# A change to a kernel

A Trainium2 kernel in raw Bass for eight cores. Each change is traced through the code before it is run; then its result is given, and at the end why.

## The inputs

From the reference program:

~~~python
kernel_name = 'mk_recurrent_d2_jaxref_1024_f71ae9'
~~~

The reference program's inputs, by name, type and shape, before any split over the cores:

~~~text
L0_attn_x: float32 [8, 2048, 1024]
L0_attn_Wz: float32 [1024, 1024]
L0_attn_bz: float32 [1024]
L0_attn_Wh: float32 [1024, 1024]
L0_attn_bh: float32 [1024]
L0_ffn_w_gate: int32 [3072, 1024]
L0_ffn_w_up: int32 [3072, 1024]
L0_ffn_w_down: int32 [1024, 3072]
L1_attn_W_qkv: float32 [3072, 1024]
L1_ffn_W_r: float32 [1024, 1024]
L1_ffn_W_k: float32 [1024, 1024]
L1_ffn_W_v: float32 [1024, 1024]
L1_ffn_mu_r: float32 [1024]
L1_ffn_mu_k: float32 [1024]
~~~

## The kernel

This version passes the check below. Parts that the changes do not touch are left out, as marked.

~~~python
import collections
import contextlib
import numpy as np
import ml_dtypes
import concourse.bass as bass
import concourse.mybir as mybir
from concourse.bass_utils import run_bass_kernel_spmd
F32 = mybir.dt.float32
BF16 = mybir.dt.bfloat16
I32 = mybir.dt.int32
AF = mybir.ActivationFunctionType
ALU = mybir.AluOpType
AX = mybir.AxisListType
D, T, H = 1024, 2048, 3072
HT = 1024
SP = 512
NC8, NM, NT = 8, 24, 16
QSCALE = float(D) ** -0.5
FSCALE = 1.0 / (127.0 * 127.0)
EPS_LN = 1e-5
EPS_A = 1e-8
XN = 0
HB = XN + 16384
X1 = HB + 24576
XRK = X1 + 16384
TMP = XRK + 16384
WR = TMP + 8192
ZZ = WR + 8192
ST = ZZ + 10240
SQ = ST + 2048
COLS = SQ + 2048
KACT, WQ, WK = HB, HB + 8192, HB + 16384
PT0, PB = HB, HB + 16384
XRH, XKH = (XRK, X1), (XRK + 8192, X1 + 8192)
WD = ZZ
HS = ZZ + 6144
GG = HS + 2048
MD, ACCX, ACCQ = ST, HS, ST
AQK = ZZ
class Sem:
    def __init__(self, h, name):
        self.h, self.name, self.n = h, name, 0
class Line:
    def __init__(self, eng, sem=None, own=False):
        self.eng, self.sem, self.own, self.seen = eng, sem, own, {}
    def after(self, *toks):
        if self.own:
            toks += ((self.sem, self.sem.n),)
        for t in toks:
            if t is not None and t[1] > self.seen.get(t[0].name, 0):
                self.eng.wait_ge(t[0].h, t[1])
                self.seen[t[0].name] = t[1]
    def did(self, ins):
        ins.then_inc(self.sem.h, 1)
        self.sem.n += 1
        return (self.sem, self.sem.n)
def build_program():
    nc = bass.Bass("TRN2", target_bir_lowering=False)
    te, ve, se = nc.tensor, nc.vector, nc.scalar
    def din(name, shape, dt):
        return nc.dram_tensor(name, shape, dt, kind="ExternalInput").ap()
# ... lines 62 to 65 left out
    cb = din("cb", [128, 32], F32)
    wg = din("wg", [NM, 128, D], I32)
# ... lines 68 to 75 left out
    onesd = din("onesd", [128, 128], BF16)
    identd = din("identd", [128, 128], BF16)
    out = nc.dram_tensor("out", [D, T], F32, kind="ExternalOutput").ap()
    x1s = nc.dram_tensor("x1s", [NC8, 128, T], F32, kind="Internal").ap()
    gs = nc.dram_tensor("gs", [NC8, 128, T], BF16, kind="Internal").ap()
    es = contextlib.ExitStack()
    S = es.enter_context(nc.sbuf_tensor("S", [128, COLS], BF16))
    ones = es.enter_context(nc.sbuf_tensor("ones", [128, 128], BF16))
    ident = es.enter_context(nc.sbuf_tensor("ident", [128, 128], BF16))
    CB = es.enter_context(nc.sbuf_tensor("CB", [128, 64], F32))
    BN = es.enter_context(nc.sbuf_tensor("BN", [128, 16 * 12], F32))
    MV = es.enter_context(nc.sbuf_tensor("MV", [128, 64], F32))
    DG = es.enter_context(nc.sbuf_tensor("DG", [128, 256], BF16))
    PS = es.enter_context(nc.psum_tensor("PS", [128, 4096], F32))
    def bf(col, n):
        return S[:, col:col + n]
    def fp(col, n):
        return S[:, col:col + 2 * n].bitcast(F32)
    def sem(name):
        return Sem(es.enter_context(nc.semaphore(name)), name)
    def sems(name, n):
        return [sem(f"{name}{i}") for i in range(n)]
    DGB = DG[:, 0:8]
    PE, DVE, ACT = Line(te, sem("s_pe")), Line(ve, sem("s_dve"), True), Line(se, sem("s_act"), True)
    POOL, SYN = Line(nc.gpsimd, sem("s_pool"), True), Line(nc.sync)
    def dma(line, dst, src, s):
        line.eng.dma_start(dst, src).then_inc(s.h, 16)
        s.n += 16
        return (s, s.n)
    def dma_t(dst, src, s):
        SYN.eng.dma_start_transpose(dst, src).then_inc(s.h, 16)
        s.n += 16
        return (s, s.n)
    bank_free = [None] * 8
    ring = collections.deque(range(8))
    def bank():
        b = ring[0]
        ring.rotate(-1)
        PE.after(bank_free[b])
        return b
    def ps(b, n=512):
        return PS[:, b * 512:b * 512 + n]
    def psb(b):
        return PS[:, b * 512:(b + 1) * 512].bitcast(BF16)
    def mms(dst, pairs):
        n = len(pairs)
        for i, (l, r) in enumerate(pairs):
            ins = te.matmul(dst, l, r, start=(i == 0), stop=(i == n - 1))
        return PE.did(ins)
    def mul(o, a, b):
        return DVE.did(ve.tensor_mul(o, a, b))
    def chunks(ap, c):
        return ap.rearrange("p (c j) -> p c j", c=c)
    wseq = []
    w_sem = sems("s_w", 8)
    w_free = [None] * 8
    w_tok = []
    def w_load():
        k = len(w_tok)
        if k < len(wseq):
            POOL.after(w_free[k % 8])
            w_tok.append(dma(POOL, bf(WR + (k % 8) * 1024, 1024), wseq[k], w_sem[k % 8]))
    def w_done(k, tok):
        w_free[k % 8] = tok
        w_load()
    def w_tile(k, c):
        return S[:, WR + (k % 8) * 1024 + c * 128:WR + (k % 8) * 1024 + (c + 1) * 128]
    for h in range(2):
        for m in range(NM):
# ... lines 145 to 155 left out
    def d_load():
        k = len(d_tok)
        if k < 16:
            POOL.after(d_free[k % 2])
            d_tok.append(dma(POOL, bf(WD + (k % 2) * 3072, 3072), wd[k % 8], d_sem[k % 2]))
    with es:
        c_sem, i_sem = sem("s_c"), sem("s_i")
        xk_sem = sems("s_xk", 8)
        NBZ, BH, MUR, MUK, EPS = 32, 8, 16, 24, 40
        def x_tile(i):
            return fp(X1 + (i % 8) * 2048, 1024)
        xk_tok = []
        def xk_load(i):
            xk_tok.append(dma(SYN, x_tile(i), xk[i * 128:(i + 1) * 128, :], xk_sem[i % 8]))
        xk_load(0)
        i_tok = dma(SYN, ident[:], identd, i_sem)
        for i in range(1, 4):
            xk_load(i)
        eps_tok = DVE.did(ve.memset(CB[:, EPS:EPS + 1], EPS_LN))
        POOL.did(nc.gpsimd.memset(MV[:, 56:60], -0.5))
        ACT.after(eps_tok)
        ACT.did(se.activation(CB[:, EPS + 1:EPS + 2], CB[:, EPS:EPS + 1], AF.Silu))
        PE.after(i_tok)
        ln0_tok = {}
        xn_tok = {}
        xnb_free = [None] * 4
        xfree = {}
        nb_tok, tr_tok = {}, {}
        def ln0_stats(i):
            DVE.after(xk_tok[i])
            x = x_tile(i)
            b = BN[:, i * 12:i * 12 + 12]
            DVE.did(ve.bn_stats(b[:, 0:6], x[:, 0:512]))
            t = DVE.did(ve.bn_stats(b[:, 6:12], x[:, 512:1024]))
            DVE.after(t)
            ln0_tok[i] = DVE.did(ve.bn_aggr(MV[:, i * 2:i * 2 + 2], b))
        def ln0_rstd(i, n=1):
            var = MV[:, i * 2:(i + n) * 2].rearrange("p (t k) -> p t k", k=2)[:, :, 1:2]
            rs, half = [MV[:, o:o + n].rearrange("p (t k) -> p t k", k=1) for o in (32 + i, 56)]
            POOL.after(ln0_tok[i + n - 1])
            t = POOL.did(nc.gpsimd.tensor_scalar(rs, var, EPS_LN, None, ALU.add))
            POOL.after(t)
            t = POOL.did(nc.gpsimd.tensor_tensor(rs, rs, half, ALU.pow))
            for q in range(i, i + n):
                ln0_tok[q] = t
            if n == 1:
                POOL.after(t)
                nb_tok[i] = POOL.did(nc.gpsimd.tensor_scalar(MV[:, 48 + i:49 + i], MV[:, i * 2:i * 2 + 1],
                                                             MV[:, 32 + i:33 + i], -1.0, ALU.mult, ALU.mult))
        def ln0_norm(i, act=False):
            xb = bf(XRK + (i % 4) * 1024, 1024)
            mean, rstd, nb = MV[:, i * 2:i * 2 + 1], MV[:, 32 + i:33 + i], MV[:, 48 + i:49 + i]
            if act:
                ACT.after(nb_tok[i], xnb_free[i % 4])
                t = ACT.did(se.activation(xb, x_tile(i), AF.Identity, scale=rstd, bias=nb))
            else:
                DVE.after(ln0_tok[i], xnb_free[i % 4])
                t = DVE.did(ve.tensor_scalar(xb, x_tile(i), mean, rstd, ALU.subtract, ALU.mult))
            ln0_tok[i] = t
            xfree[i] = t
        def ln0_transpose(i, dve=False, copy=True):
            xb = bf(XRK + (i % 4) * 1024, 1024)
            PE.after(ln0_tok[i])
            b = bank()
            for c in range(NC8):
                ins = te.transpose(psb(b)[:, c * 128:(c + 1) * 128], xb[:, c * 128:(c + 1) * 128], ident[:])
            t = PE.did(ins)
            xnb_free[i % 4] = t
            tr_tok[i] = (b, t)
            if copy:
                ln0_copy(i, dve)
        def ln0_copy(i, dve=False):
            b, t = tr_tok[i]
            h, off = i // 8, (i % 8) * 128
            dst = chunks(bf(XN + h * 8192, 8192), 8)[:, :, off:off + 128]
            if dve:
                DVE.after(t)
                t = DVE.did(ve.tensor_copy(dst, chunks(psb(b), 8)))
            else:
                ACT.after(t)
                t = ACT.did(se.activation(dst, chunks(psb(b), 8), AF.Identity))
            bank_free[b] = t
            xn_tok[i] = t
        def w_pair():
            w_load()
            w_load()
        def keep_warm(n):
            for _ in range(n):
                te.matmul(PS[:, 7 * 512:7 * 512 + 128], ident[:], ident[:], start=True, stop=True)
        ln0_stats(0)
        ln0_rstd(0)
        POOL.after(xk_tok[1])
        w_pair()
        ln0_norm(0, True)
        ln0_transpose(0)
        keep_warm(16)
        ln0_stats(1)
        ln0_rstd(1)
        SYN.after(ln0_tok[1])
        xk_load(4)
        xk_load(5)
        w_pair()
        ln0_norm(1, True)
        ln0_transpose(1, True, False)
        keep_warm(8)
        ln0_stats(2)
        ln0_rstd(2)
        SYN.after(ln0_tok[2])
        xk_load(6)
        xk_load(7)
        c_tok = dma(SYN, CB[:, 0:32], cb, c_sem)
        c_tok = dma(SYN, ones[:], onesd, c_sem)
        ln0_norm(2, True)
        ln0_transpose(2)
        ln0_stats(3)
        ln0_rstd(3)
        w_pair()
        ln0_copy(1, True)
        ln0_norm(3)
        ln0_transpose(3, True)
        keep_warm(10)
        ln0_stats(4)
        ln0_rstd(4)
        ln0_norm(4, True)
        ln0_stats(5)
        ln0_rstd(5)
        w_pair()
        def span1_a():
            ln0_norm(5, True)
            ln0_stats(6)
            ln0_rstd(6)
        def span1_b():
            ln0_transpose(5)
            ln0_norm(6, True)
            ln0_stats(7)
            ln0_rstd(7)
        early0 = [span1_a, span1_b, lambda: ln0_norm(7), lambda: None]
        early0_mid = [None, lambda: ln0_transpose(4), lambda: ln0_transpose(6), lambda: ln0_transpose(7, True)]
        late0 = collections.deque()
        for i in range(8, NT, 4):
            late0.append(lambda i=i: [ln0_stats(q) for q in range(i, i + 4)])
            late0.append(lambda i=i: (ln0_rstd(i, 4), [ln0_norm(q) for q in range(i, i + 4)]))
            late0.append(lambda: None)
            late0.append(lambda i=i: [ln0_transpose(q) for q in range(i, i + 2)])
            late0.append(lambda i=i: [ln0_transpose(q) for q in range(i + 2, i + 4)])
        hs_free = collections.deque([None] * 4)
        hs_slot = collections.deque(range(4))
        h_tok = {}
        def xn_span(h, c, s):
            return S[:, XN + h * 8192 + c * 1024 + s * 512:XN + h * 8192 + c * 1024 + (s + 1) * 512]
        def gate_up(h, m, s, k, mid=None):
            PE.after(w_tok[k])
            bg = bank()
            mm = mms(ps(bg), [(w_tile(k, c), xn_span(h, c, s)) for c in range(NC8)])
            q = hs_slot[0]
            hs_slot.rotate(-1)
            sil = bf(HS + q * 512, 512)
            ACT.after(mm, hs_free.popleft())
            at = ACT.did(se.activation(sil, ps(bg), AF.Silu, scale=1.0 / 127.0))
            bank_free[bg] = at
            if mid:
                mid()
            PE.after(w_tok[k + 1])
            bu = bank()
            mm = mms(ps(bu), [(w_tile(k + 1, c), xn_span(h, c, s)) for c in range(NC8)])
            DVE.after(mm, at)
            vt = mul(bf(HB + m * 1024 + s * 512, 512), sil, ps(bu))
            bank_free[bu] = vt
            hs_free.append(vt)
            h_tok[m, s] = vt
            return mm
        x1_sem = sems("s_x1", 8)
        xs_sem = sems("s_xs", 8)
        x_tok, xs_tok, x1_tok = {}, {}, {}
        g_free = [None, None]
        mix_free = [None, None]
        scan_tok = {}
        CAR = 48
        def x_load(h, e):
            x_tok[h, e] = dma(SYN, fp(X1 + e * 2048, 1024), xt[e * 128:(e + 1) * 128, h * HT:(h + 1) * HT], x1_sem[e])
        acc_tok = {}
        sq_free = [None]
        HILO = [TMP + i * 1024 for i in range(4)]
        def stat_chunk(h, e):
            accx, accq, sq = fp(ACCX, 1024), fp(ACCQ, 1024), fp(SQ, 1024)
            xe = fp(X1 + e * 2048, 1024)
            ACT.after(x1_tok[h, e], sq_free[0])
            if e == 0:
                DVE.after()
                ACT.after((DVE.sem, DVE.sem.n))
                acc_tok[h] = ACT.did(se.activation(accq, xe, AF.Square))
                return
            t = ACT.did(se.activation(sq, xe, AF.Square))
            DVE.after()
            DVE.did(ve.tensor_add(accx, fp(X1, 1024) if e == 1 else accx, xe))
            DVE.after(t, acc_tok[h])
            sq_free[0] = acc_tok[h] = DVE.did(ve.tensor_add(accq, accq, sq))
            if e < 6:
                return
            for i, a in enumerate((accx, accq)):
                DVE.after(mix_free[0])
                t = DVE.did(ve.tensor_copy(bf(HILO[2 * i], 1024), a))
                DVE.after(t)
                acc_tok[h] = DVE.did(ve.tensor_sub(bf(HILO[2 * i + 1], 1024), a, bf(HILO[2 * i], 1024)))
        def down_mix(h, e, kd, k):
            gslot = GG + (e % 2) * 1024
            PE.after(d_tok[kd])
            gt = None
            for s in range(2):
                b = bank()
                if e == 0:
                    PE.after(h_tok[NM - 1, s])
                mm = mms(ps(b), [(S[:, WD + (kd % 2) * 3072 + m * 128:WD + (kd % 2) * 3072 + (m + 1) * 128],
                                  bf(HB + m * 1024 + s * 512, 512)) for m in range(NM)])
                ACT.after(mm, g_free[e % 2])
                gt = ACT.did(se.activation(bf(gslot + s * 512, 512), ps(b), AF.Silu, scale=FSCALE))
                bank_free[b] = gt
            d_free[kd % 2] = mm
            d_load()
            if e:
                stat_chunk(h, e - 1)
            av = fp(TMP + (e % 2) * 4096, 1024)
            zv = fp(TMP + (e % 2) * 4096 + 2048, 1024)
            PE.after(w_tok[k], w_tok[k + 1])
            for s in range(2):
                c0 = slice(s * 512, (s + 1) * 512)
                b = bank()
                mm = mms(ps(b), [(w_tile(k, c), xn_span(h, c, s)) for c in range(NC8)])
                ACT.after(mm, mix_free[e % 2])
                at = ACT.did(se.activation(av[:, c0], ps(b), AF.Tanh, scale=0.5, bias=CB[:, NBZ + e:NBZ + e + 1]))
                bank_free[b] = at
                b = bank()
                mm = mms(ps(b), [(w_tile(k + 1, c), xn_span(h, c, s)) for c in range(NC8)])
                DVE.after(at)
                zt = DVE.did(ve.tensor_scalar(zv[:, c0], av[:, c0], 0.5, 0.5, ALU.mult, ALU.add))
                DVE.after(zt, mm)
                bt = DVE.did(ve.scalar_tensor_tensor(zv[:, c0], ps(b), CB[:, BH + e:BH + e + 1], zv[:, c0],
                                                     ALU.add, ALU.mult))
                bank_free[b] = bt
            w_done(k, mm)
            w_done(k + 1, mm)
            t = DVE.did(ve.tensor_scalar(av, av, -0.5, 0.5 + EPS_A, ALU.mult, ALU.add))
            DVE.after(t, bt, scan_tok.get(e))
            init = 0.0 if h == 0 else CB[:, CAR + e:CAR + e + 1]
            t = DVE.did(ve.tensor_tensor_scan(zv, av, zv, init, ALU.mult, ALU.add))
            DVE.after(t)
            if h == 0:
                scan_tok[e] = DVE.did(ve.tensor_copy(CB[:, CAR + e:CAR + e + 1], zv[:, 1023:1024]))
            DVE.after(gt)
            t = mul(zv, zv, bf(gslot, 1024))
            g_free[e % 2] = t
            DVE.after(t, x_tok[h, e])
            x1v = fp(X1 + e * 2048, 1024)
            t = DVE.did(ve.tensor_add(x1v, zv, x1v))
            mix_free[e % 2] = t
            x1_tok[h, e] = t
            SYN.after(t)
            xs_tok[h, e] = dma(SYN, x1s[e, :, h * HT:(h + 1) * HT], x1v, xs_sem[e])
            return mm
        xn1_tok = {}
        xrk_tok = {}
        def ln1_steps(h, xn_ready):
            XR, XK = XRH[h], XKH[h]
            st = {}
            xb, sq = bf(SQ, 1024), bf(SQ + 1024, 1024)
            stats = [(fp(ST, 512), fp(ST + 1024, 512)), (fp(SQ, 512), fp(SQ + 1024, 512))]
            def cast():
                xe = fp(X1 + 7 * 2048, 1024)
                DVE.after(x1_tok[h, 7], acc_tok[h])
                st["xb"] = DVE.did(ve.tensor_copy(xb, xe))
                ACT.after(x1_tok[h, 7], sq_free[0])
                st["sq"] = ACT.did(se.activation(sq, xe, AF.Square))
            def sums():
                for s in range(2):
                    c = slice(s * 512, (s + 1) * 512)
                    hl = [bf(o, 1024)[:, c] for o in HILO]
                    PE.after(acc_tok[h], st["xb"])
                    b = bank()
                    st["mx", s] = (b, mms(ps(b), [(ones[:], r) for r in (hl[0], hl[1], xb[:, c])]))
                    PE.after(st["sq"])
                    b = bank()
                    st["mq", s] = (b, mms(ps(b), [(ones[:], r) for r in (hl[2], hl[3], sq[:, c])]))
            def stat():
                tok = [None, None]
                for s in range(2):
                    mub, rstd = stats[s]
                    (bx, mx), (bq, mq) = st["mx", s], st["mq", s]
                    DVE.after(mx, st["mq", 1][1])
                    t = DVE.did(ve.tensor_scalar(mub, ps(bx), 1.0 / D, None, ALU.mult))
                    bank_free[bx] = t
                    DVE.after(t)
                    t = mul(rstd, mub, mub)
                    DVE.after(t, mq)
                    tok[s] = DVE.did(ve.scalar_tensor_tensor(rstd, ps(bq), 1.0 / D, rstd, ALU.mult, ALU.subtract))
                    bank_free[bq] = tok[s]
                for f, kw in ((AF.Ln, dict(bias=CB[:, EPS:EPS + 1])), (AF.Exp, dict(scale=-0.5))):
                    for s in range(2):
                        ACT.after(tok[s])
                        tok[s] = ACT.did(se.activation(stats[s][1], stats[s][1], f, **kw))
                st["rstd"] = tok
            def affine(q, s):
                mub, rstd = stats[s]
                xq = chunks(fp(X1 + q * 8192, 4096), 4)[:, :, s * 512:(s + 1) * 512]
                tq = chunks(fp(TMP + q * 4096, 2048), 4)
                mb = bass.broadcast_tensor_aps(xq, mub.rearrange("p (c j) -> p c j", c=1))[1]
                rb = bass.broadcast_tensor_aps(xq, rstd.rearrange("p (c j) -> p c j", c=1))[1]
                dst = chunks(bf(XN + h * 8192 + q * 4096, 4096), 4)[:, :, s * 512:(s + 1) * 512]
                DVE.after(st["mq", 1][1])
                t = DVE.did(ve.tensor_sub(tq, xq, mb))
                DVE.after(t, st["rstd"][s], xn_ready)
                xn1_tok[h, s] = mul(dst, tq, rb)
            steps = [lambda: None, cast, lambda: (sums(), stat())]
            for s in range(2):
                for q in range(2):
                    steps.append(lambda q=q, s=s: affine(q, s))
            def edge():
                xf = chunks(bf(XN + h * 8192, 8192), 8)[:, :, 0:1]
                DVE.after(xn1_tok[h, 0], xn1_tok[h, 1])
                if h == 1:
# ... lines 475 to 505 left out
        def step(queue, n=1):
            for _ in range(n):
                if queue:
                    queue.popleft()()
        pe_tok = None
        late1 = None
        for h in range(2):
# ... lines 513 to 515 left out
            for n, (m, s) in enumerate(order):
                k = wpos + 2 * m
                if m == 0:
                    for i in range(8 * h + 4 * s, 8 * h + 4 * s + 4):
                        PE.after(xn_tok[i])
                first = h == 0 and n < 8
                mm = gate_up(h, m, s, k, early0_mid[n] if first and n < 4 else None)
                if first and n < 4:
                    early0[n]()
                if first and n == 3:
                    SYN.after(w_tok[7])
                    for i in range(8, NT):
                        SYN.after(xfree[i - 8])
# ... lines 529 to 562 left out
        RS, TS, GO = GG, HS, ZZ
# ... lines 564 to 566 left out
        g_tok = {}
# ... lines 568 to 581 left out
        def ps2(b):
            return PS[:, b * 512:(b + 2) * 512]
        def both_spans(k, col):
            bs = []
            for s in range(2):
                b = bank()
                mm = mms(ps(b), [(w_tile(k, c), S[:, col + c * 1024 + s * 512:col + c * 1024 + (s + 1) * 512])
                                 for c in range(NC8)])
                bs.append(b)
            assert bs[1] == bs[0] + 1
            return bs, mm
        more = more_loads()
        for h in range(2):
            XR, XK = XRH[h], XKH[h]
# ... lines 596 to 612 left out
            for o in range(NC8):
# ... lines 614 to 633 left out
                if h == 0:
                    step(late1, 2 if o in (1, 3) else 1)
                next(more, None)
            wpos += 2 * NC8
            rk_pe = mm
        PE.after(fold_tok)
        aq_tok = None
        for c in range(NC8):
            for hf in range(2):
                b = bank()
                mm = mms(ps(b), [(S[:, WQ + e * 1024 + c * 128:WQ + e * 1024 + (c + 1) * 128],
                                  S[:, WK + e * 1024 + hf * 512:WK + e * 1024 + (hf + 1) * 512]) for e in range(NC8)])
                ACT.after(mm, t_free, *go_tok)
                aq_tok = ACT.did(se.activation(bf(AQK + c * 1024 + hf * 512, 512), ps(b), AF.Identity))
                bank_free[b] = aq_tok
        fold_pe = mm
        VV, YY = X1, XRK
        v_tok = {}
        y_tok = {}
        def xn_tile(tt, c):
            col = XN + (tt // 8) * 8192 + c * 1024 + (tt % 8) * 128
            return S[:, col:col + 128]
        def v_unit(tt, hf):
            PE.after(wvt_tok)
            b = bank()
            mm = mms(ps(b), [(xn_tile(tt, c), S[:, TMP + c * 1024 + hf * 512:TMP + c * 1024 + (hf + 1) * 512])
                             for c in range(NC8)])
            DVE.after(mm, *[xs_tok[1, e] for e in range(NC8)])
            v_tok[tt, hf] = DVE.did(ve.tensor_copy(bf(VV + tt * 1024 + hf * 512, 512), ps(b)))
            bank_free[b] = v_tok[tt, hf]
        def y_unit(e, q):
            PE.after(aq_tok)
            b = bank()
            mm = mms(ps(b), [(S[:, AQK + c * 1024 + e * 128:AQK + c * 1024 + (e + 1) * 128], xn_span(q // 2, c, q % 2))
                             for c in range(NC8)])
            DVE.after(mm)
            y_tok[e, q] = DVE.did(ve.tensor_copy(bf(YY + e * 2048 + q * 512, 512), ps(b)))
            bank_free[b] = y_tok[e, q]
        vq = collections.deque((tt, hf) for tt in range(NT) for hf in range(2))
        for e in range(NC8):
            y_unit(e, 0)
        for _ in range(8):
            v_unit(*vq.popleft())
        ring = collections.deque([4, 5, 6, 7])
        s_free = list(bank_free[0:4])
        pt_sem = sems("s_pt", 4)
        pb_free = [None] * 4
        pt_tok = {}
        pt_free = [None, None]
        XC, GC, RB = WR, WR + 4096, WR + 6144
        OUTC = [ZZ + 8192, ZZ + 9216, ST, ST + 1024]
        xc_sem, gc_sem, o_sem = sems("s_xc", 4), sems("s_gc", 4), sems("s_o", 4)
        xc_tok, gc_tok, o_tok = {}, {}, {}
        fin_free = [None] * 4
        rb_tok = {}
        rbuf_free = [None, None]
        dg_free = [None]
        def fin_load(n):
            q, dc = n // 8, n % 8
            SYN.after(fin_free[n % 4], rk_pe, xs_tok[0, dc], xs_tok[1, dc], g_tok[dc, q // 2])
            xc_tok[n] = dma(SYN, fp(XC + (n % 4) * 1024, 512), x1s[dc, :, q * 512:(q + 1) * 512], xc_sem[n % 4])
            gc_tok[n] = dma(SYN, bf(GC + (n % 4) * 512, 512), gs[dc, :, q * 512:(q + 1) * 512], gc_sem[n % 4])
        for n in range(4):
            fin_load(n)
        def mx(j, i):
            return CB[:, 56 + (j % 2) * 4 + i:57 + (j % 2) * 4 + i]
        exp_tok = {}
        def scores(j):
            for e in range(NC8):
                PE.after(y_tok[e, j // 4])
            PE.after(*s_free)
            t = []
            for sp in range(4):
                mm = mms(ps(sp), [(S[:, YY + c * 2048 + j * 128:YY + c * 2048 + (j + 1) * 128],
                                   xn_span(sp // 2, c, sp % 2)) for c in range(NC8)])
                if sp % 2:
                    DVE.after(mm, exp_tok.get(j - 2))
                    t.append(DVE.did(ve.reduce_max(mx(j, sp // 2), PS[:, (sp - 1) * 512:(sp + 1) * 512], axis=AX.X)))
            DVE.after(*t)
            t = DVE.did(ve.tensor_scalar(mx(j, 2), mx(j, 0), mx(j, 1), -QSCALE, ALU.max, ALU.mult))
            ACT.after(t, pb_free[j % 4], fold_pe)
            exp_tok[j] = ACT.did(se.activation(bf(PB + (j % 4) * 2048, 2048), PS[:, 0:2048], AF.Exp, scale=QSCALE,
                                               bias=mx(j, 2), accum_out=mx(j, 3)))
            s_free[:] = [exp_tok[j]]
        def p_transpose(j):
            q, i = j // 4, j % 4
            dst = chunks(bf(PT0 + (q % 2) * 8192, 8192), 16)[:, :, i * 128:(i + 1) * 128]
            SYN.after(exp_tok[j], pt_free[q % 2], fold_pe)
            pt_tok[j] = pb_free[j % 4] = dma_t(dst, bf(PB + (j % 4) * 2048, 2048), pt_sem[j % 4])
        dg_tok = {}
        def recip(j):
            q, i = j // 4, j % 4
            DVE.after(exp_tok[j])
            rc = CB[:, 42 + (j % 4):43 + (j % 4)]
            t = DVE.did(ve.reciprocal(rc, mx(j, 3)))
            DVE.after(t, dg_free[0])
            t = DVE.did(ve.tensor_scalar(DG[:, 0:128], ident[:], rc, None, ALU.mult))
            DVE.after(t)
            dg_tok[j] = DVE.did(ve.scalar_tensor_tensor(DG[:, 128:256], ident[:], rc, DG[:, 0:128],
                                                        ALU.mult, ALU.subtract))
        def spread(j):
            q, i = j // 4, j % 4
            b = bank()
            PE.after(dg_tok[j])
            te.matmul(PS[:, b * 512:b * 512 + 128], ones[:], DG[:, 0:128], start=True, stop=False)
            mm = PE.did(te.matmul(PS[:, b * 512:b * 512 + 128], ones[:], DG[:, 128:256], start=False, stop=True))
            dg_free[0] = mm
            DVE.after(mm, rbuf_free[q % 2])
            rb_tok[q] = DVE.did(ve.tensor_copy(fp(RB + (q % 2) * 1024 + i * 256, 128), PS[:, b * 512:b * 512 + 128]))
            bank_free[b] = rb_tok[q]
        def av_mms(q, dc, lo=0, hi=512):
            for tt in range(NT):
                PE.after(v_tok[tt, dc // 4])
            for j in range(4 * q, 4 * q + 4):
                PE.after(pt_tok[j])
            b = bank()
            mm = mms(ps(b, hi - lo), [(S[:, VV + tt * 1024 + dc * 128:VV + tt * 1024 + (dc + 1) * 128],
                                       S[:, PT0 + (q % 2) * 8192 + tt * 512 + lo:PT0 + (q % 2) * 8192 + tt * 512 + hi])
                                      for tt in range(NT)])
            pt_free[q % 2] = mm
            return b, mm
        def av_scale(q, dc):
            n = q * 8 + dc
            DVE.after(rb_tok[q], gc_tok[n], o_tok.get(n - 4))
            rbuf_free[q % 2] = mul(fp(OUTC[n % 4], 512), fp(RB + (q % 2) * 1024, 512), bf(GC + (n % 4) * 512, 512))
        def av_out(q, dc, b, mm, lo=0, hi=512):
            n = q * 8 + dc
            ov = fp(OUTC[n % 4], 512)[:, lo:hi]
            DVE.after(mm, xc_tok[n])
            t = mul(ov, ps(b, hi - lo), ov)
            bank_free[b] = t
            DVE.after(t)
            t = DVE.did(ve.tensor_add(ov, ov, fp(XC + (n % 4) * 1024, 512)[:, lo:hi]))
            fin_free[n % 4] = t
            SYN.after(t)
            o_tok[n] = dma(SYN, out[dc * 128:(dc + 1) * 128, q * 512 + lo:q * 512 + hi], ov, o_sem[n % 4])
            if n + 4 < 32:
                fin_load(n + 4)
        def av_unit(q, dc):
            b, mm = av_mms(q, dc)
            av_scale(q, dc)
            av_out(q, dc, b, mm)
        late = collections.deque()
        for j in range(NT):
            q, i = j // 4, j % 4
            scores(j)
            if i:
                p_transpose(j)
            if j:
                spread(j - 1)
            if q < 3:
                y_unit(2 * i, q + 1)
                y_unit(2 * i + 1, q + 1)
            if q == 0:
                late.extend(lambda u=vq.popleft(): v_unit(*u) for _ in range(6))
            else:
                late.extend([lambda q=q, d=2 * i: av_unit(q - 1, d), lambda q=q, d=2 * i + 1: av_unit(q - 1, d)])
            while len(late) > 2:
                late.popleft()()
            if not i:
                p_transpose(j)
            recip(j)
        while late:
            late.popleft()()
        bank_free[0:4] = s_free * 4
        ring.extend([0, 1, 2, 3])
        first = av_mms(3, 0)
        spread(NT - 1)
        av_scale(3, 0)
        av_out(3, 0, *first)
        for dc in range(1, 7):
            av_unit(3, dc)
        two = [(av_mms(3, 7, lo, lo + 256), lo) for lo in (0, 256)]
        av_scale(3, 7)
        for u, lo in two:
            av_out(3, 7, *u, lo, lo + 256)
        SYN.after(*[o_tok[n] for n in range(28, 32)])
    return nc
def pack_w(W, nM, nK):
    W = np.asarray(W)
    W4 = W.reshape(nM, 128, nK, 128)
    return np.ascontiguousarray(W4.transpose(0, 3, 2, 1)).reshape(nM, 128, nK * 128)
def cols(v):
    return np.asarray(v, np.float32).reshape(NC8, 128).T
# ... lines 818 to 839 left out
def kernel(L0_attn_x, L0_attn_Wz, L0_attn_bz, L0_attn_Wh, L0_attn_bh,
# ... lines 841 to 843 left out
    B = x.shape[0]
# ... lines 845 to 860 left out
~~~

## The check

Each version is built for the chip and then run in the instruction-level simulator with its race detector on. The run must end, and the outputs must be finite and agree with the reference within bounds. A version can fail by a data race, a semaphore race, a deadlock, NaN or inf, wrong values, a read of memory that it has not written, or a refusal by the build. The simulator fills memory that was never written with NaN and refuses most reads of bytes that still belong to an earlier tile.

## Change 1, to the kernel above

~~~diff
--- before.py
+++ after.py
@@ -30,7 +30,7 @@
 SQ = ST + 2048
 COLS = SQ + 2048
 KACT, WQ, WK = HB, HB + 8192, HB + 16384
-PT0, PB = HB, HB + 16384
+PT, PB = (HB, HB + 8192, TMP), HB + 16384
 XRH, XKH = (XRK, X1), (XRK + 8192, X1 + 8192)
 WD = ZZ
 HS = ZZ + 6144
@@ -85,7 +85,7 @@
     CB = es.enter_context(nc.sbuf_tensor("CB", [128, 64], F32))
     BN = es.enter_context(nc.sbuf_tensor("BN", [128, 16 * 12], F32))
     MV = es.enter_context(nc.sbuf_tensor("MV", [128, 64], F32))
-    DG = es.enter_context(nc.sbuf_tensor("DG", [128, 256], BF16))
+    DG = es.enter_context(nc.sbuf_tensor("DG", [128, 8], BF16))
     PS = es.enter_context(nc.psum_tensor("PS", [128, 4096], F32))
     def bf(col, n):
         return S[:, col:col + n]
@@ -130,11 +130,11 @@
     w_sem = sems("s_w", 8)
     w_free = [None] * 8
     w_tok = []
-    def w_load():
+    def w_load(q=POOL):
         k = len(w_tok)
         if k < len(wseq):
-            POOL.after(w_free[k % 8])
-            w_tok.append(dma(POOL, bf(WR + (k % 8) * 1024, 1024), wseq[k], w_sem[k % 8]))
+            q.after(w_free[k % 8])
+            w_tok.append(dma(q, bf(WR + (k % 8) * 1024, 1024), wseq[k], w_sem[k % 8]))
     def w_done(k, tok):
         w_free[k % 8] = tok
         w_load()
@@ -165,12 +165,20 @@
         def x_tile(i):
             return fp(X1 + (i % 8) * 2048, 1024)
         xk_tok = []
+        def w_pair(q=POOL):
+            w_load(q)
+            w_load(q)
         def xk_load(i):
             xk_tok.append(dma(SYN, x_tile(i), xk[i * 128:(i + 1) * 128, :], xk_sem[i % 8]))
         xk_load(0)
         i_tok = dma(SYN, ident[:], identd, i_sem)
         for i in range(1, 4):
             xk_load(i)
+        w_pair(SYN)
+        for i in range(4, 8):
+            xk_load(i)
+        c_tok = dma(SYN, CB[:, 0:32], cb, c_sem)
+        c_tok = dma(SYN, ones[:], onesd, c_sem)
         eps_tok = DVE.did(ve.memset(CB[:, EPS:EPS + 1], EPS_LN))
         POOL.did(nc.gpsimd.memset(MV[:, 56:60], -0.5))
         ACT.after(eps_tok)
@@ -180,7 +188,7 @@
         xn_tok = {}
         xnb_free = [None] * 4
         xfree = {}
-        nb_tok, tr_tok = {}, {}
+        nb_tok, tr_tok, both_tok = {}, {}, {}
         def ln0_stats(i):
             DVE.after(xk_tok[i])
             x = x_tile(i)
@@ -189,19 +197,28 @@
             t = DVE.did(ve.bn_stats(b[:, 6:12], x[:, 512:1024]))
             DVE.after(t)
             ln0_tok[i] = DVE.did(ve.bn_aggr(MV[:, i * 2:i * 2 + 2], b))
+        def ln0_stats_act(i):
+            x, m = x_tile(i), MV[:, 60:61]
+            junk = bf(XRK + (i % 4) * 1024, 1024)
+            ACT.after(xk_tok[i])
+            t = ACT.did(se.activation(junk, x, AF.Identity, scale=-1.0 / (32 * D), accum_out=m))
+            ACT.after(t)
+            ln0_tok[i] = ACT.did(se.activation(junk, x, AF.Square, scale=1.0 / 32, bias=m,
+                                               accum_out=MV[:, i * 2 + 1:i * 2 + 2]))
         def ln0_rstd(i, n=1):
             var = MV[:, i * 2:(i + n) * 2].rearrange("p (t k) -> p t k", k=2)[:, :, 1:2]
             rs, half = [MV[:, o:o + n].rearrange("p (t k) -> p t k", k=1) for o in (32 + i, 56)]
-            POOL.after(ln0_tok[i + n - 1])
+            POOL.after(*[ln0_tok[q] for q in range(i, i + n)])
             t = POOL.did(nc.gpsimd.tensor_scalar(rs, var, EPS_LN, None, ALU.add))
             POOL.after(t)
             t = POOL.did(nc.gpsimd.tensor_tensor(rs, rs, half, ALU.pow))
             for q in range(i, i + n):
                 ln0_tok[q] = t
-            if n == 1:
-                POOL.after(t)
-                nb_tok[i] = POOL.did(nc.gpsimd.tensor_scalar(MV[:, 48 + i:49 + i], MV[:, i * 2:i * 2 + 1],
-                                                             MV[:, 32 + i:33 + i], -1.0, ALU.mult, ALU.mult))
+        def ln0_bias(i, act=False):
+            m, f = (MV[:, 60:61], 32.0) if act else (MV[:, i * 2:i * 2 + 1], -1.0)
+            POOL.after(ln0_tok[i])
+            nb_tok[i] = POOL.did(nc.gpsimd.tensor_scalar(MV[:, 48 + i:49 + i], m, MV[:, 32 + i:33 + i], f,
+                                                         ALU.mult, ALU.mult))
         def ln0_norm(i, act=False):
             xb = bf(XRK + (i % 4) * 1024, 1024)
             mean, rstd, nb = MV[:, i * 2:i * 2 + 1], MV[:, 32 + i:33 + i], MV[:, 48 + i:49 + i]
@@ -236,54 +253,61 @@
                 t = ACT.did(se.activation(dst, chunks(psb(b), 8), AF.Identity))
             bank_free[b] = t
             xn_tok[i] = t
-        def w_pair():
-            w_load()
-            w_load()
+        def ln0_copy_both(i):
+            b, t = tr_tok[i]
+            h, off = i // 8, (i % 8) * 128
+            dst = chunks(bf(XN + h * 8192, 8192), 8)[:, :, off:off + 128]
+            src = chunks(psb(b), 8)
+            DVE.after(t)
+            tv = DVE.did(ve.tensor_copy(dst[:, 0:4, :], src[:, 0:4, :]))
+            ACT.after(t)
+            ta = ACT.did(se.activation(dst[:, 4:8, :], src[:, 4:8, :], AF.Identity))
+            both_tok[i] = tv
+            bank_free[b] = xn_tok[i] = ta
         def keep_warm(n):
             for _ in range(n):
                 te.matmul(PS[:, 7 * 512:7 * 512 + 128], ident[:], ident[:], start=True, stop=True)
         ln0_stats(0)
         ln0_rstd(0)
+        ln0_bias(0)
         POOL.after(xk_tok[1])
         w_pair()
         ln0_norm(0, True)
-        ln0_transpose(0)
-        keep_warm(16)
+        ln0_transpose(0, True, False)
+        keep_warm(24)
         ln0_stats(1)
         ln0_rstd(1)
-        SYN.after(ln0_tok[1])
-        xk_load(4)
-        xk_load(5)
-        w_pair()
+        ln0_bias(1)
+        ln0_stats_act(2)
         ln0_norm(1, True)
         ln0_transpose(1, True, False)
-        keep_warm(8)
-        ln0_stats(2)
-        ln0_rstd(2)
-        SYN.after(ln0_tok[2])
-        xk_load(6)
-        xk_load(7)
-        c_tok = dma(SYN, CB[:, 0:32], cb, c_sem)
-        c_tok = dma(SYN, ones[:], onesd, c_sem)
+        keep_warm(4)
+        ln0_stats(3)
+        ln0_copy(0, True)
+        ln0_rstd(2, 2)
+        ln0_bias(2, True)
+        w_pair()
         ln0_norm(2, True)
-        ln0_transpose(2)
-        ln0_stats(3)
-        ln0_rstd(3)
-        w_pair()
+        ln0_norm(3)
+        ln0_transpose(3, True, False)
         ln0_copy(1, True)
-        ln0_norm(3)
-        ln0_transpose(3, True)
+        ln0_copy(3, True)
+        ln0_transpose(2, True, False)
+        ln0_copy_both(2)
         keep_warm(10)
         ln0_stats(4)
         ln0_rstd(4)
+        ln0_bias(4)
         ln0_norm(4, True)
         ln0_stats(5)
         ln0_rstd(5)
+        ln0_bias(5)
         w_pair()
         def span1_a():
             ln0_norm(5, True)
             ln0_stats(6)
             ln0_rstd(6)
+            ln0_bias(6)
         def span1_b():
             ln0_transpose(5)
             ln0_norm(6, True)
@@ -291,13 +315,15 @@
             ln0_rstd(7)
         early0 = [span1_a, span1_b, lambda: ln0_norm(7), lambda: None]
         early0_mid = [None, lambda: ln0_transpose(4), lambda: ln0_transpose(6), lambda: ln0_transpose(7, True)]
+        x_sem = sems("s_xt", 4)
+        def ln0_dma(i):
+            SYN.after(ln0_tok[i])
+            dst = chunks(bf(XN + 8192, 8192), 8)[:, :, (i % 8) * 128:(i % 8 + 1) * 128]
+            xn_tok[i] = xnb_free[i % 4] = dma_t(dst, bf(XRK + (i % 4) * 1024, 1024), x_sem[i % 4])
         late0 = collections.deque()
-        for i in range(8, NT, 4):
-            late0.append(lambda i=i: [ln0_stats(q) for q in range(i, i + 4)])
-            late0.append(lambda i=i: (ln0_rstd(i, 4), [ln0_norm(q) for q in range(i, i + 4)]))
-            late0.append(lambda: None)
-            late0.append(lambda i=i: [ln0_transpose(q) for q in range(i, i + 2)])
-            late0.append(lambda i=i: [ln0_transpose(q) for q in range(i + 2, i + 4)])
+        for i in range(8, NT):
+            late0.append(lambda i=i: (ln0_stats(i), ln0_rstd(i)))
+            late0.append(lambda i=i: (ln0_norm(i), ln0_dma(i)))
         hs_free = collections.deque([None] * 4)
         hs_slot = collections.deque(range(4))
         h_tok = {}
@@ -333,9 +359,9 @@
         CAR = 48
         def x_load(h, e):
             x_tok[h, e] = dma(SYN, fp(X1 + e * 2048, 1024), xt[e * 128:(e + 1) * 128, h * HT:(h + 1) * HT], x1_sem[e])
-        acc_tok = {}
+        acc_tok, hl_tok = {}, {}
         sq_free = [None]
-        HILO = [TMP + i * 1024 for i in range(4)]
+        HILO = [TMP + 4096 + i * 1024 for i in range(4)]
         def stat_chunk(h, e):
             accx, accq, sq = fp(ACCX, 1024), fp(ACCQ, 1024), fp(SQ, 1024)
             xe = fp(X1 + e * 2048, 1024)
@@ -347,16 +373,25 @@
                 return
             t = ACT.did(se.activation(sq, xe, AF.Square))
             DVE.after()
-            DVE.did(ve.tensor_add(accx, fp(X1, 1024) if e == 1 else accx, xe))
+            src = fp(X1, 1024) if e == 1 else fp(TMP, 1024) if e == 7 else accx
+            accx = fp(TMP, 1024) if e >= 6 else accx
+            if e == 6:
+                DVE.after(mix_free[0])
+            ta = DVE.did(ve.tensor_add(accx, src, xe))
+            if e == 7:
+                DVE.after(ta)
+                hilo(0, accx)
             DVE.after(t, acc_tok[h])
             sq_free[0] = acc_tok[h] = DVE.did(ve.tensor_add(accq, accq, sq))
-            if e < 6:
-                return
-            for i, a in enumerate((accx, accq)):
-                DVE.after(mix_free[0])
-                t = DVE.did(ve.tensor_copy(bf(HILO[2 * i], 1024), a))
-                DVE.after(t)
-                acc_tok[h] = DVE.did(ve.tensor_sub(bf(HILO[2 * i + 1], 1024), a, bf(HILO[2 * i], 1024)))
+            if e == 7:
+                DVE.after(acc_tok[h])
+                acc_tok[h] = hilo(1, accq)
+        def hilo(i, a):
+            DVE.after(mix_free[1])
+            t = DVE.did(ve.tensor_copy(bf(HILO[2 * i], 1024), a))
+            DVE.after(t)
+            hl_tok[i] = DVE.did(ve.tensor_sub(bf(HILO[2 * i + 1], 1024), a, bf(HILO[2 * i], 1024)))
+            return hl_tok[i]
         def down_mix(h, e, kd, k):
             gslot = GG + (e % 2) * 1024
             PE.after(d_tok[kd])
@@ -417,24 +452,14 @@
         def ln1_steps(h, xn_ready):
             XR, XK = XRH[h], XKH[h]
             st = {}
-            xb, sq = bf(SQ, 1024), bf(SQ + 1024, 1024)
             stats = [(fp(ST, 512), fp(ST + 1024, 512)), (fp(SQ, 512), fp(SQ + 1024, 512))]
-            def cast():
-                xe = fp(X1 + 7 * 2048, 1024)
-                DVE.after(x1_tok[h, 7], acc_tok[h])
-                st["xb"] = DVE.did(ve.tensor_copy(xb, xe))
-                ACT.after(x1_tok[h, 7], sq_free[0])
-                st["sq"] = ACT.did(se.activation(sq, xe, AF.Square))
             def sums():
-                for s in range(2):
-                    c = slice(s * 512, (s + 1) * 512)
-                    hl = [bf(o, 1024)[:, c] for o in HILO]
-                    PE.after(acc_tok[h], st["xb"])
-                    b = bank()
-                    st["mx", s] = (b, mms(ps(b), [(ones[:], r) for r in (hl[0], hl[1], xb[:, c])]))
-                    PE.after(st["sq"])
-                    b = bank()
-                    st["mq", s] = (b, mms(ps(b), [(ones[:], r) for r in (hl[2], hl[3], sq[:, c])]))
+                for i, key in enumerate(("mx", "mq")):
+                    PE.after(hl_tok[i])
+                    for s in range(2):
+                        b = bank()
+                        st[key, s] = (b, mms(ps(b), [(ones[:], bf(HILO[2 * i + k], 1024)[:, s * 512:(s + 1) * 512])
+                                                     for k in range(2)]))
             def stat():
                 tok = [None, None]
                 for s in range(2):
@@ -464,7 +489,7 @@
                 t = DVE.did(ve.tensor_sub(tq, xq, mb))
                 DVE.after(t, st["rstd"][s], xn_ready)
                 xn1_tok[h, s] = mul(dst, tq, rb)
-            steps = [lambda: None, cast, lambda: (sums(), stat())]
+            steps = [lambda: None, lambda: stat_chunk(h, 7), lambda: None, lambda: (sums(), stat())]
             for s in range(2):
                 for q in range(2):
                     steps.append(lambda q=q, s=s: affine(q, s))
@@ -517,7 +542,7 @@
                 k = wpos + 2 * m
                 if m == 0:
                     for i in range(8 * h + 4 * s, 8 * h + 4 * s + 4):
-                        PE.after(xn_tok[i])
+                        PE.after(xn_tok[i], both_tok.get(i))
                 first = h == 0 and n < 8
                 mm = gate_up(h, m, s, k, early0_mid[n] if first and n < 4 else None)
                 if first and n < 4:
@@ -637,17 +662,18 @@
             wpos += 2 * NC8
             rk_pe = mm
         PE.after(fold_tok)
-        aq_tok = None
-        for c in range(NC8):
-            for hf in range(2):
+        aq_tok = {}
+        for hf in range(2):
+            for c in range(NC8):
                 b = bank()
                 mm = mms(ps(b), [(S[:, WQ + e * 1024 + c * 128:WQ + e * 1024 + (c + 1) * 128],
                                   S[:, WK + e * 1024 + hf * 512:WK + e * 1024 + (hf + 1) * 512]) for e in range(NC8)])
                 ACT.after(mm, t_free, *go_tok)
-                aq_tok = ACT.did(se.activation(bf(AQK + c * 1024 + hf * 512, 512), ps(b), AF.Identity))
-                bank_free[b] = aq_tok
+                aq_tok[hf] = ACT.did(se.activation(bf(AQK + c * 1024 + hf * 512, 512), ps(b), AF.Identity))
+                bank_free[b] = aq_tok[hf]
         fold_pe = mm
         VV, YY = X1, XRK
+        pt_free = [None] * 3
         v_tok = {}
         y_tok = {}
         def xn_tile(tt, c):
@@ -659,10 +685,11 @@
             mm = mms(ps(b), [(xn_tile(tt, c), S[:, TMP + c * 1024 + hf * 512:TMP + c * 1024 + (hf + 1) * 512])
                              for c in range(NC8)])
             DVE.after(mm, *[xs_tok[1, e] for e in range(NC8)])
+            pt_free[2] = mm
             v_tok[tt, hf] = DVE.did(ve.tensor_copy(bf(VV + tt * 1024 + hf * 512, 512), ps(b)))
             bank_free[b] = v_tok[tt, hf]
         def y_unit(e, q):
-            PE.after(aq_tok)
+            PE.after(aq_tok[e // 4])
             b = bank()
             mm = mms(ps(b), [(S[:, AQK + c * 1024 + e * 128:AQK + c * 1024 + (e + 1) * 128], xn_span(q // 2, c, q % 2))
                              for c in range(NC8)])
@@ -672,27 +699,25 @@
         vq = collections.deque((tt, hf) for tt in range(NT) for hf in range(2))
         for e in range(NC8):
             y_unit(e, 0)
-        for _ in range(8):
+        while ring[0] != 4:
+            ring.rotate(-1)
+        for _ in range(4):
             v_unit(*vq.popleft())
         ring = collections.deque([4, 5, 6, 7])
         s_free = list(bank_free[0:4])
         pt_sem = sems("s_pt", 4)
         pb_free = [None] * 4
         pt_tok = {}
-        pt_free = [None, None]
-        XC, GC, RB = WR, WR + 4096, WR + 6144
+        XC, GC = WR, WR + 4096
         OUTC = [ZZ + 8192, ZZ + 9216, ST, ST + 1024]
         xc_sem, gc_sem, o_sem = sems("s_xc", 4), sems("s_gc", 4), sems("s_o", 4)
         xc_tok, gc_tok, o_tok = {}, {}, {}
         fin_free = [None] * 4
-        rb_tok = {}
-        rbuf_free = [None, None]
-        dg_free = [None]
         def fin_load(n):
             q, dc = n // 8, n % 8
-            SYN.after(fin_free[n % 4], rk_pe, xs_tok[0, dc], xs_tok[1, dc], g_tok[dc, q // 2])
-            xc_tok[n] = dma(SYN, fp(XC + (n % 4) * 1024, 512), x1s[dc, :, q * 512:(q + 1) * 512], xc_sem[n % 4])
-            gc_tok[n] = dma(SYN, bf(GC + (n % 4) * 512, 512), gs[dc, :, q * 512:(q + 1) * 512], gc_sem[n % 4])
+            POOL.after(fin_free[n % 4], rk_pe, xs_tok[0, dc], xs_tok[1, dc], g_tok[dc, q // 2])
+            xc_tok[n] = dma(POOL, fp(XC + (n % 4) * 1024, 512), x1s[dc, :, q * 512:(q + 1) * 512], xc_sem[n % 4])
+            gc_tok[n] = dma(POOL, bf(GC + (n % 4) * 512, 512), gs[dc, :, q * 512:(q + 1) * 512], gc_sem[n % 4])
         for n in range(4):
             fin_load(n)
         def mx(j, i):
@@ -712,35 +737,21 @@
             DVE.after(*t)
             t = DVE.did(ve.tensor_scalar(mx(j, 2), mx(j, 0), mx(j, 1), -QSCALE, ALU.max, ALU.mult))
             ACT.after(t, pb_free[j % 4], fold_pe)
-            exp_tok[j] = ACT.did(se.activation(bf(PB + (j % 4) * 2048, 2048), PS[:, 0:2048], AF.Exp, scale=QSCALE,
-                                               bias=mx(j, 2), accum_out=mx(j, 3)))
+            pb = bf(PB + (j % 4) * 2048, 2048)
+            lg, nb = [CB[:, 42 + (j % 2) * 2 + i:43 + (j % 2) * 2 + i] for i in range(2)]
+            t = ACT.did(se.activation(pb, PS[:, 0:2048], AF.Exp, scale=QSCALE, bias=mx(j, 2), accum_out=mx(j, 3)))
+            ACT.after(t)
+            t = ACT.did(se.activation(lg, mx(j, 3), AF.Ln))
+            ACT.after(t)
+            t = ACT.did(se.activation(nb, lg, AF.Identity, scale=-1.0, bias=mx(j, 2)))
+            ACT.after(t)
+            exp_tok[j] = ACT.did(se.activation(pb, PS[:, 0:2048], AF.Exp, scale=QSCALE, bias=nb))
             s_free[:] = [exp_tok[j]]
         def p_transpose(j):
             q, i = j // 4, j % 4
-            dst = chunks(bf(PT0 + (q % 2) * 8192, 8192), 16)[:, :, i * 128:(i + 1) * 128]
-            SYN.after(exp_tok[j], pt_free[q % 2], fold_pe)
+            dst = chunks(bf(PT[q % 3], 8192), 16)[:, :, i * 128:(i + 1) * 128]
+            SYN.after(exp_tok[j], pt_free[q % 3], fold_pe)
             pt_tok[j] = pb_free[j % 4] = dma_t(dst, bf(PB + (j % 4) * 2048, 2048), pt_sem[j % 4])
-        dg_tok = {}
-        def recip(j):
-            q, i = j // 4, j % 4
-            DVE.after(exp_tok[j])
-            rc = CB[:, 42 + (j % 4):43 + (j % 4)]
-            t = DVE.did(ve.reciprocal(rc, mx(j, 3)))
-            DVE.after(t, dg_free[0])
-            t = DVE.did(ve.tensor_scalar(DG[:, 0:128], ident[:], rc, None, ALU.mult))
-            DVE.after(t)
-            dg_tok[j] = DVE.did(ve.scalar_tensor_tensor(DG[:, 128:256], ident[:], rc, DG[:, 0:128],
-                                                        ALU.mult, ALU.subtract))
-        def spread(j):
-            q, i = j // 4, j % 4
-            b = bank()
-            PE.after(dg_tok[j])
-            te.matmul(PS[:, b * 512:b * 512 + 128], ones[:], DG[:, 0:128], start=True, stop=False)
-            mm = PE.did(te.matmul(PS[:, b * 512:b * 512 + 128], ones[:], DG[:, 128:256], start=False, stop=True))
-            dg_free[0] = mm
-            DVE.after(mm, rbuf_free[q % 2])
-            rb_tok[q] = DVE.did(ve.tensor_copy(fp(RB + (q % 2) * 1024 + i * 256, 128), PS[:, b * 512:b * 512 + 128]))
-            bank_free[b] = rb_tok[q]
         def av_mms(q, dc, lo=0, hi=512):
             for tt in range(NT):
                 PE.after(v_tok[tt, dc // 4])
@@ -748,19 +759,15 @@
                 PE.after(pt_tok[j])
             b = bank()
             mm = mms(ps(b, hi - lo), [(S[:, VV + tt * 1024 + dc * 128:VV + tt * 1024 + (dc + 1) * 128],
-                                       S[:, PT0 + (q % 2) * 8192 + tt * 512 + lo:PT0 + (q % 2) * 8192 + tt * 512 + hi])
+                                       S[:, PT[q % 3] + tt * 512 + lo:PT[q % 3] + tt * 512 + hi])
                                       for tt in range(NT)])
-            pt_free[q % 2] = mm
+            pt_free[q % 3] = mm
             return b, mm
-        def av_scale(q, dc):
-            n = q * 8 + dc
-            DVE.after(rb_tok[q], gc_tok[n], o_tok.get(n - 4))
-            rbuf_free[q % 2] = mul(fp(OUTC[n % 4], 512), fp(RB + (q % 2) * 1024, 512), bf(GC + (n % 4) * 512, 512))
         def av_out(q, dc, b, mm, lo=0, hi=512):
             n = q * 8 + dc
             ov = fp(OUTC[n % 4], 512)[:, lo:hi]
-            DVE.after(mm, xc_tok[n])
-            t = mul(ov, ps(b, hi - lo), ov)
+            DVE.after(mm, xc_tok[n], gc_tok[n], o_tok.get(n - 4))
+            t = mul(ov, ps(b, hi - lo), bf(GC + (n % 4) * 512, 512)[:, lo:hi])
             bank_free[b] = t
             DVE.after(t)
             t = DVE.did(ve.tensor_add(ov, ov, fp(XC + (n % 4) * 1024, 512)[:, lo:hi]))
@@ -771,40 +778,26 @@
                 fin_load(n + 4)
         def av_unit(q, dc):
             b, mm = av_mms(q, dc)
-            av_scale(q, dc)
             av_out(q, dc, b, mm)
-        late = collections.deque()
+        late = collections.deque(lambda u=vq.popleft(): v_unit(*u) for _ in range(7))
         for j in range(NT):
             q, i = j // 4, j % 4
             scores(j)
-            if i:
-                p_transpose(j)
-            if j:
-                spread(j - 1)
+            p_transpose(j)
             if q < 3:
                 y_unit(2 * i, q + 1)
                 y_unit(2 * i + 1, q + 1)
             if q == 0:
-                late.extend(lambda u=vq.popleft(): v_unit(*u) for _ in range(6))
+                late.extend(lambda u=vq.popleft(): v_unit(*u) for _ in range((6, 5, 5, 5)[i]))
             else:
                 late.extend([lambda q=q, d=2 * i: av_unit(q - 1, d), lambda q=q, d=2 * i + 1: av_unit(q - 1, d)])
-            while len(late) > 2:
+            while len(late) > (7 if q < 3 else (6, 5, 4, 0)[i]):
                 late.popleft()()
-            if not i:
-                p_transpose(j)
-            recip(j)
-        while late:
-            late.popleft()()
         bank_free[0:4] = s_free * 4
         ring.extend([0, 1, 2, 3])
-        first = av_mms(3, 0)
-        spread(NT - 1)
-        av_scale(3, 0)
-        av_out(3, 0, *first)
-        for dc in range(1, 7):
+        for dc in range(7):
             av_unit(3, dc)
         two = [(av_mms(3, 7, lo, lo + 256), lo) for lo in (0, 256)]
-        av_scale(3, 7)
         for u, lo in two:
             av_out(3, 7, *u, lo, lo + 256)
         SYN.after(*[o_tok[n] for n in range(28, 32)])
~~~

### Trace

1. Hunks in diff order.
 - `PT` becomes three regions (HB, HB+8192, TMP); `DG` shrinks to 8 columns.
 - `w_load(q)` may issue from SYN; loads 0 and 1, xk tiles 4..7, `cb` and `onesd` move to the start on SYN.
 - `ln0_stats_act` (MV[:,60], MV[:,5], XRK slot 2), `ln0_bias`, and an `ln0_rstd` that waits for all its tiles.
 - `ln0_copy_both`: DVE and ACT share the copy of one PSUM bank. The start sequence is reordered.
 - Tiles 8..15 are transposed by DMA with sems `s_xt`.
 - `stat_chunk` gains e=7 and moves the late accx to TMP; HILO moves to TMP+4096; `cast` goes; `sums` uses two matmuls per group.
 - `both_tok` joins the first PE waits; `aq_tok` is kept per hf.
 - `v_unit` records `pt_free[2]`; the banks are rotated; `fin_load` moves to POOL.
 - Softmax normalises by Ln and a second Exp; recip, spread, `rb_tok` and RB go; the late queue keeps 7 units.

2. `DG`: the printed remaining use is `DGB = DG[:, 0:8]`, which fits. The DG[:,128:256] uses are removed.

3. Weight loads: SYN issues k=0,1 into slots 0,1 with sems s_w0,s_w1; POOL issues 2,3, then 4,5, then 6,7. Eight tokens exist before `w_tok[7]` is used. k=8 increments s_w0 from POOL only after `w_free[0]`, so two queues never have increments of one sem in flight. Closed.

4. xk tiles 4..7 write X1 slots 4..7, each its first write. `cb` writes CB[:,0:32], while EPS is column 40. `c_tok` is 32 after two DMAs, a full count.

5. Tile 2 statistics: `scale=-1.0 / (32 * D)` with accumulation gives -mean/32. Square(x/32 - mean/32) summed gives the sum of squared deviations over 1024, the variance, since D=1024. `ACT.after(t)` orders m. `ln0_bias(2, True)` multiplies by 32, giving -mean*rstd. MV[:,4] stays unwritten; is it read? `var` takes columns 5 and 7 only, and the act form of norm reads nb and rstd. `half` is MV[:,56:58], set by the POOL memset, and POOL waits on itself. Column 60 lies beyond 48+7 and 56..59. Closed.

6. Tokens nb_tok 0,1,2,4,5,6 are made before the matching ACT norms; 3 and 7 use DVE. XRK slot 2 is rewritten by ACT, which waits its own semaphore.

7. Banks at the start: transposes 0,1,3,2 take banks 0,1,2,3; keep_warm writes bank 7. Copies 0,1,3 are each one DVE read. Tile 2 sits in bank 3: `psb(b)` is 512 fp32 viewed as 1024 bf16, exactly one 2 KiB bank on 128 partitions.

8. `ln0_copy_both(2)`: `DVE.after(t)`, then `tensor_copy(dst[:, 0:4, :], src[:, 0:4, :])`; `ACT.after(t)`, then activation on `src[:, 4:8, :]`. Here t is the PE token of the transpose. Does either engine wait for the other? ACT waits for t and its own previous count (norm 2). DVE waits for t and its own copy of tile 3. Neither names tv or ta. Both reads touch bank 3 in all four quadrants, at columns 0..255 and 256..511 in fp32 terms. The Trainium skill's PSUM page says that any two different engines on one bank and quadrant collide, ScalarE read with VectorE read included, even at disjoint columns. Both become ready on the same PE token, so overlap is likely. Destinations are disjoint, so no byte race exists; the conflict is of the bank.

9. Reuse of bank 3: `bank_free[b]` holds only ta. The next writer comes after gate_up n=0, before which PE waits `both_tok.get(2)`, so both reads have ended. Neither this wait nor any other separates the two reads from each other.

10. DMA transposes: tile 8 goes from XRK slot 0 to XN+8192, sem x_sem[0] 16; tile 12 goes to 32 after its norm waited `xnb_free[0]`. Tile 15 uses slot 3, value 32. PE waits `xn_tok` for h=1 at m==0. All DMA transposes are issued from SYN, one stream. Where late0 is stepped, and how later writes to XRK are ordered, is partly left out (edge).

11. `stat_chunk`: e=1..5 accumulate in HS. For e=6 src is HS and the output is TMP[0:2048], after `mix_free[0]`; down_mix e=7 then uses TMP+4096. For e=7 the sum is in place in TMP, then `hilo(0)` after `mix_free[1]` writes TMP+4096..6144 and `hilo(1)` TMP+6144..8192. All eight chunks are counted once. `sums` waits `hl_tok[i]`; affine waits the last mq matmul before overwriting TMP. The ln1 list grows by one step; the end of that list is left out (ln1_steps), so nothing is concluded.

12. V units: 4 before the loop, 7 queued, then 6+5+5+5, total 32. After j=3, 7 remain; j=4,5,6 pop two each, j=7 pops the last and av(0,0). At j=8 `p_transpose` writes TMP after `pt_free[2]`, the last v matmul. At j=11 av(0,7) is popped; at j=12 PT[0] is overwritten after `pt_free[0]`, that matmul. At j=15 the limit 0 empties the queue. Closed.

13. Softmax: lg and nb occupy CB 42..45, clear of EPS 40,41 and CAR 48. Each ACT step waits the previous; the final bias is -max*scale - ln(sum), giving probabilities. The s_free token is the second Exp, so PE cannot overwrite banks 0..3 early. The mx slot for j+2 waits `exp_tok[j]`.

14. `aq_tok[e // 4]`: e=0..3 read columns below 512 of each c, hf 0. The rotation puts the four v units on banks 4..7; `s_free` waits all of 0..3. `fin_load` on POOL keeps its waits; GC and XC reads precede `fin_free`. `av_out` waits gc, xc and `o_tok(n-4)`. Every wait refers to an earlier issued token, so no cycle appears.

15. Weighing: the only printed fault is step 8, the two unordered engine reads of PSUM bank 3, met near the start, before any output. It has no closing line. What remains uncertain is whether the checker counts read against read; by the hardware rule it is a bank conflict. The forecast is a failure by a PSUM bank conflict in `ln0_copy_both`.

Verdict before the run: it fails with a data race (chance of passing: 39 in 100).

### Result

The version was refused by the build.

~~~text
ValueError: only gpsimd can initiate dmas that cast (dtypes that differ, or float32r to float32r), but attempted to cast in_=AP(tensor=DRamTensorHandle(name='wg', shape=VecI64([24, 128, 1024]), dtype=dt.int32, base_partition=0, manual_sbuf_range=None, manual_base_name=None, donated_from=None), offset=0, ap=[[1024, 128], [1, 1024]], const_val=None, runtime_checks=(), dep_tracking_offset=None) to out=AP(tensor=SBTensorHandle(name='S', shape=VecI64([128, 104448]), dtype=dt.bfloat16, base_partition=0, manual_sbuf_range=None, manual_base_name=None, donated_from=None), offset=81920, ap=[[104448, 128], [1, 1024]], const_val=None, runtime_checks=(), dep_tracking_offset=None)
  line 177, in build_program: w_pair(SYN)
  line 169, in w_pair: w_load(q)
  line 137, in w_load: w_tok.append(dma(q, bf(WR + (k % 8) * 1024, 1024), wseq[k], w_sem[k % 8]))
  line 102, in dma: line.eng.dma_start(dst, src).then_inc(s.h, 16)
~~~

## Trying a fix

The message refuses a DMA that casts and is not issued by gpsimd. Its source is `wg`, int32 of shape [24, 128, 1024]; its destination is `S`, bfloat16, at offset 81920, which is `WR`: 16384 + 24576 + 16384 + 16384 + 8192. So it is weight load k=0, slot 0. The change added `w_pair(SYN)`, which calls `w_load(q)` and then `dma(q, ...)`, so the sync engine issues a converting copy. Every earlier weight load came from POOL. The repair has to put loads 0 and 1 on POOL. Changing that call suffices, because every other printed `w_pair()` and `w_done` uses the POOL default. The `cb` and `onesd` loads keep their dtype on SYN, and `ln0_dma` moves bfloat16 to bfloat16, so neither repeats the slip.

~~~diff
--- before.py
+++ after.py
@@ -175,5 +175,5 @@
         for i in range(1, 4):
             xk_load(i)
-        w_pair(SYN)
+        w_pair()
         for i in range(4, 8):
             xk_load(i)
~~~

POOL may cast, and loads 0 and 1 still take slots 0 and 1 with their own semaphores, ahead of loads 2 to 7, with no buffer or count changed. The build stopped at the first such load, so later faults could be hidden: the two unordered reads of bank 3 in `ln0_copy_both`, or the longer `late0` and `steps` lists against left-out lines. No printed byte race is found, so passing is somewhat more likely than not. Chance of passing: 66 in 100.

The patched version failed with a data race.

~~~text
PsumBankConflict: PSUM bank conflict (core 0): DVE READ(PS) and the earlier Activation READ(PS) both use PSUM bank 3, partitions 0-31, and nothing orders them: the earlier instruction is Activation instruction #7 and engine DVE is only synchronized with Activation instructions through #6. Two engines may not access one 2048-byte PSUM bank within the same 32-partition quadrant at the same time, reads included and whether or not their bytes overlap (here partitions 0-127 on Activation and 0-127 on DVE): the bank is one single-ported RAM per partition and the hardware does not arbitrate. On trn2 the NEFF runs to completion and NRT reports TRAINIUM_NC_ERROR_TYPE_PSUM_COLLISION (NRT_EXEC_COMPLETED_WITH_ERR, code 1004), a colliding read can return corrupted data and a colliding Activation or DVE write is mostly dropped; measured for every pairing of a PE write, an Activation read or write and a DVE read or write in one block, clean across quadrants and across banks. Order the two with a semaphore wait, or put them on different banks. (neuron-cc's scheduler fences such pairs, in a pass conc
~~~

### A second try, on top of the first

The first try's cause was right: the cast refusal is gone, and a second fault that it hid now shows. The message, cut at its end, names bank 3, DVE READ and Activation instruction #7. Counting the ACT instructions gives the Silu, norm 0, two for `ln0_stats_act(2)`, norm 1, norm 2, and then #7, the copy in `ln0_copy_both(2)`. Transposes 0, 1, 3, 2 take banks 0 to 3, so tile 2 is in bank 3. Step 8 found this: DVE and ACT both wait only for the transpose token `t`. The two reads need an order. Making ACT wait for `tv`, which is issued first, supplies it; a second bank would disturb the even bank count that `assert bs[1] == bs[0] + 1` needs. Other printed bank readers are ordered by their tokens.

~~~diff
--- before.py
+++ after.py
@@ -261,5 +261,5 @@
             DVE.after(t)
             tv = DVE.did(ve.tensor_copy(dst[:, 0:4, :], src[:, 0:4, :]))
-            ACT.after(t)
+            ACT.after(t, tv)
             ta = ACT.did(se.activation(dst[:, 4:8, :], src[:, 4:8, :], AF.Identity))
             both_tok[i] = tv
~~~

ACT now reads bank 3 only after the DVE read has ended, and `bank_free[b]`, which holds `ta`, covers both reads. `tv` waits only for the transpose and earlier DVE work, so no cycle forms. No bank, buffer or count changes. What remains is a later fault not yet reached: the `late0` list of 16 entries, the extra step in `ln1_steps`, or the reuse of `XRK` after `ln0_dma`, each resting partly on left-out lines. Chance of passing: 75 in 100.

The patched version passed the check.

The runs confirm both repairs: loads 0 and 1 on POOL pass the build, and `ACT.after(t, tv)` orders the two reads of bank 3. The patched version was not run on a chip. It gives up issuing those loads from SYN and the overlap of the two reads, so `both_tok` now adds nothing. Giving DVE and ACT different 32-partition quadrants of the bank could keep that overlap; this was not tried.

## Why change 1 failed

The rule that decides the first fault is that only gpsimd may start a DMA that casts; the Trainium skill's DMA page gives it. Before the change, the literal `POOL` inside `w_load` kept every load of `wseq` on that engine.

The second fault falls under the rule of the skill's PSUM page: two engines may not access one bank in the same quadrant at once, reads included, whichever columns they read. Before the change, `ln0_copy` gave each transposed tile to one engine, DVE or ACT, so no second reader existed.

On a chip. The build refuses this version, so no program exists and nothing reaches a chip.

The trace in hindsight. Step 3 went wrong. It took "SYN issues k=0,1 into slots 0,1", checked semaphores and slots, and ended "Closed." It assumed that the issuing engine makes no difference to the load and never compared dtypes. The printed lines were enough to raise the question: `wg` is declared `I32`, `S` is `BF16`, and `bf` returns a slice of `S` with no bitcast. `wseq` is filled in left-out lines, but in the first kernel `w_load` issued every load of it from POOL.

Step 15 called step 8 "the only printed fault", which was false, because the cast came first. Step 8 itself holds: once the build succeeded, the next run stopped at that pair of reads. That run also settles what step 15 left uncertain, since the checker does count read against read.

To carry over. When a change moves a DMA from gpsimd to another engine's queue, compare the dtype of the source view with that of the destination view, as well as checking semaphores; a DMA that casts, float32r to float32r included, may be issued only from gpsimd.
